# Graph network of SAGE, GRU, GIN and GAT layers over edges

A Trainium2 kernel in raw Bass, and a series of changes to it. Each change is traced through the code, then its result is given.

The kernel runs SAGE, GRU, GIN and GAT layers on a graph of 3125 nodes and 100000 edges, with node features kept in SBUF as 25 tiles of 128 columns. Dense stages are cut into seven column blocks ordered by the `piece` semaphores, and whole stages are ordered by `turn`. GIN and GAT edge passes walk 220 steps of 512 edges: the sync engine loads edge data into rings, gpsimd gathers source rows, the tensor engine projects and scatters through one-hot matrices, and the scalar and vector engines make the one-hots, scores and sums. The first GIN pass also turns each step's one-hots, copies them into two staging buffers and stores them to DRAM, and the GAT passes load them back into `OHT` and `OHTB`. Large buffers such as `hr`, `w1` and `w2` are reused between stages, so counted semaphore waits decide when a slot may be overwritten.

## The inputs

The reference program's inputs, by name, type and shape:

~~~text
x: float32 [3125, 128]
src: int32 [100000]
dst: int32 [100000]
edge_attr_16: float32 [100000, 16]
edge_attr_32: float32 [100000, 32]
edge_type_9: int32 [100000]
L0_gnn_Wl1: float32 [128, 128]
L0_gnn_bl1: float32 [128]
L0_gnn_Wr1: float32 [128, 128]
L0_gnn_Wl2: float32 [128, 128]
L0_gnn_bl2: float32 [128]
L0_gnn_Wr2: float32 [128, 128]
L1_gnn_W_msg: float32 [128, 128]
L1_gnn_b_msg: float32 [128]
L1_gnn_edge_embed: float32 [9, 128]
L1_gnn_W_ih: float32 [384, 128]
L1_gnn_W_hh: float32 [384, 128]
L1_gnn_b_ih: float32 [384]
L1_gnn_b_hh: float32 [384]
L2_gnn_vn_emb: float32 [1, 128]
L2_gnn_conv_edge_w: float32 [3, 16, 128]
L2_gnn_conv_edge_b: float32 [3, 128]
L2_gnn_conv_w1: float32 [3, 128, 256]
L2_gnn_conv_b1: float32 [3, 256]
L2_gnn_conv_w2: float32 [3, 256, 128]
L2_gnn_conv_b2: float32 [3, 128]
L2_gnn_bn_gamma: float32 [3, 128]
L2_gnn_bn_beta: float32 [3, 128]
L2_gnn_vn_w1: float32 [2, 128, 256]
L2_gnn_vn_b1: float32 [2, 256]
L2_gnn_vn_g1: float32 [2, 256]
L2_gnn_vn_be1: float32 [2, 256]
L2_gnn_vn_w2: float32 [2, 256, 128]
L2_gnn_vn_b2: float32 [2, 128]
L2_gnn_vn_g2: float32 [2, 128]
L2_gnn_vn_be2: float32 [2, 128]
L3_gnn_Wl0: float32 [128, 128]
L3_gnn_bl0: float32 [128]
L3_gnn_Wr0: float32 [128, 128]
L3_gnn_br0: float32 [128]
L3_gnn_We0: float32 [32, 128]
L3_gnn_att0: float32 [4, 32]
L3_gnn_b0: float32 [128]
L3_gnn_g0: float32 [128]
L3_gnn_be0: float32 [128]
L3_gnn_Wl1: float32 [128, 128]
L3_gnn_bl1: float32 [128]
L3_gnn_Wr1: float32 [128, 128]
L3_gnn_br1: float32 [128]
L3_gnn_We1: float32 [32, 128]
L3_gnn_att1: float32 [4, 32]
L3_gnn_b1: float32 [128]
L3_gnn_g1: float32 [128]
L3_gnn_be1: float32 [128]
L3_gnn_Wl2: float32 [128, 128]
L3_gnn_bl2: float32 [128]
L3_gnn_Wr2: float32 [128, 128]
L3_gnn_br2: float32 [128]
L3_gnn_We2: float32 [32, 128]
L3_gnn_att2: float32 [1, 128]
L3_gnn_b2: float32 [128]
L3_gnn_g2: float32 [128]
L3_gnn_be2: float32 [128]
~~~

## The kernel

This version passes the check below. Parts that the changes do not touch are left out, as marked.

~~~python
import concourse.bass as bass
from concourse import mybir
from contextlib import ExitStack
F32, I32 = mybir.dt.float32, mybir.dt.int32
ALU, ACT, AX = mybir.AluOpType, mybir.ActivationFunctionType, mybir.AxisListType
P = 128
D = 128
N, E = 3125, 100000
TILES = -(-N // P)
NP = TILES * P
CH = 4
GE = CH * P
GROUPS = -(-E // GE)
CHUNKS = GROUPS * CH
EP = GROUPS * GE
STEPS = GROUPS + TILES - 1
RING = 8
PEEL = 12
NSG = STEPS + 4
NSP = STEPS + 12
BF16, F16 = mybir.dt.bfloat16, mybir.dt.float16
TYPES = 9
CROWS = GROUPS // 2
BIG = 1e30
EPS = 1e-5
INV = (1.0 + EPS) ** -0.5
COLS = [(a, min(512, NP - a)) for a in range(0, NP, 512)]
DVE_SHARE, ACT_SHARE = 72, 96
AHEAD = 7
HALF = NP // 2
CB = 8
GROUPS_B = CHUNKS // CB
STEPS_B = GROUPS_B + TILES - 1
COUNTED = NP + TYPES + 1
BLOCKS = [range(4 * b, min(4 * b + 4, TILES)) for b in range(-(-TILES // 4))]
BANKS = len(BLOCKS)
assert (STEPS - PEEL) % (2 * RING) == 0 and NSG % (2 * RING) == 0 and CHUNKS % CROWS == 0
VEC_COLS = ["L2_gnn_vn_emb", "L2_gnn_conv_b1", "L2_gnn_conv_b2", "L2_gnn_bn_gamma", "L2_gnn_bn_beta", "L2_gnn_vn_b1",
            "L2_gnn_vn_g1", "L2_gnn_vn_be1", "L2_gnn_vn_b2", "L2_gnn_vn_g2", "L2_gnn_vn_be2", "L1_gnn_b_ih", "L1_gnn_b_hh",
            "L3_gnn_g0", "L3_gnn_be0", "L3_gnn_g1", "L3_gnn_be1"]
VEC_ROWS = (["L0_gnn_bl1", "L0_gnn_bl2", "L3_gnn_g2", "L3_gnn_be2"]
            + [f"L3_gnn_{v}{l}" for l in range(3) for v in ("bl", "br", "att", "b")])
def stages():
    whole = lambda *names: [(*n, False) for n in names]
    pieces = lambda *names: [(*n, True) for n in names]
    def norm(name):
        return pieces(("dve", f"{name} norm stats"), ("act", f"{name} norm root"), ("dve", f"{name} norm out"))
# ... lines 48 to 52 left out
    for l in (1, 2):
        yield from whole(("dve", f"sage {l} edges"))
        yield from pieces(("pe", f"sage {l} neighbours"), ("dve", f"sage {l} mean"), ("pe", f"sage {l} self"),
                          ("dve", f"sage {l} add"), ("act", f"sage {l} relu"))
        if l == 2:
            yield from norm("sage")
        yield from pieces(("pe", f"sage {l} transpose"), ("act", f"sage {l} transposed"))
    yield from whole(("dve", "gru edges"))
    yield from pieces(("pe", "gru messages"), ("act", "gru messages out"), ("pe", "gru r"), ("act", "gru r gate"),
                      ("pe", "gru hn"), ("dve", "gru hn gated"), ("pe", "gru in"), ("dve", "gru in add"),
# ... lines 63 to 66 left out
    for l in range(3):
        yield from pieces(("pe", f"gin {l} rows"), ("act", f"gin {l} rows out"))
        yield from whole(("dve", f"gin {l} edges"))
        if l < 2:
            yield from whole(("pe", f"gin {l} virtual up"), ("act", f"gin {l} virtual up out"),
# ... lines 72 to 78 left out
    for l in range(3):
        yield from pieces(("pe", f"gat {l} transpose"), ("act", f"gat {l} transposed"), ("pe", f"gat {l} left"),
# ... lines 81 to 83 left out
                          ("act", f"gat {l} right part 2"))
        yield from whole(("dve", f"gat {l} edges"))
        yield from norm(f"gat {l}")
    yield from pieces(("dve", "gat 2 affine"), ("act", "gat 2 relu"))
    yield from norm("last")
ORDER = list(stages())
ENGINE = {name: engine for engine, name, _ in ORDER}
TURNS = {name: sum(not s[2] for s in ORDER[:k]) for k, (_, name, _) in enumerate(ORDER)}
PIECES = {name: sum(s[2] for s in ORDER[:k]) for k, (_, name, _) in enumerate(ORDER)}
def build(nc, a, out):
    ctx = ExitStack()
    with ctx:
        def sb(name, shape, dt=F32):
            return ctx.enter_context(nc.sbuf_tensor(name, shape, dt))
        def sem(name):
            return ctx.enter_context(nc.semaphore(name))
# ... lines 100 to 102 left out
        hr = sb("hr", [P, NP])
        w1 = sb("w1", [P, NP])
        w2 = sb("w2", [P, NP])
        xrb = sb("xrb", [P, TILES * 3 * D], BF16)
        right_parts = xrb[:, :].rearrange("p (t k f) -> p k t f", k=3, f=D)
        xr = xrb[:, :].bitcast(F32)
        cnt = xr[0:TYPES + 1, :]
        rdeg = sb("rdeg", [P, TILES])
        halves = sb("halves", [P, TILES, 6])
        st = sb("st", [P, TILES, 2])
        root, rstd = sb("root", [P, TILES]), sb("rstd", [P, TILES])
        eps = sb("eps", [P, 1])
        rden = sb("rden", [P, TILES, 4])
        mx = sb("mx", [P, TILES * 4])
        ident = sb("ident", [P, P])
        iota_d = sb("iota_d", [P, P])
        iota_t = sb("iota_t", [P, TYPES])
        iota_s = sb("iota_s", [P, NSP])
        pcol = sb("pcol", [P, 3])
        ones = sb("ones", [P, P])
        selcnt = sb("selcnt", [TYPES + 1, 1])
        ends, endi, past_g = hr[:, 2000:2000 + GROUPS], hr[0:TILES - 1, 2200:2200 + GROUPS].bitcast(I32), \
            hr[:, 2400:2400 + GROUPS]
        past, gstep = hr[:, 2600:2600 + NSP], hr[:, 2900:2900 + NSP]
        gl = sb("gl", [P, 1])
        past_b, tstep_b = hr[:, 1100:1100 + STEPS_B], hr[:, 1300:1300 + STEPS_B]
        gl_b = sb("gl_b", [P, 1])
        keep = sb("keep", [P, STEPS_B])
        first_node = sb("first_node", [P, STEPS_B])
        tile_b = sb("tile_b", [1, STEPS_B], I32)
        group_b = sb("group_b", [1, STEPS_B], I32)
# ... lines 134 to 144 left out
        dloc = sb("dloc", [P, NSP * CH])
        last = sb("last", [P, NSP * CH])
        src_g = sb("src_g", [P, CHUNKS + 2 * CH], I32)
        taken_g = sb("taken_g", [1, GROUPS])
        taken_i = sb("taken_i", [1, GROUPS], I32)
        need_i = sb("need_i", [1, NSP], I32)
        slot_i = sb("slot_i", [1, NSP], I32)
        RW = CHUNKS // CROWS * P
        rows_i = hr[0:CROWS, 0:RW].bitcast(I32)
        rows_f = w2[0:CROWS, 0:RW]
        pen = w2[0:CROWS, RW:2 * RW]
        arena = sb("rows_and_onehots", [P, 2 * RING * CH * D])
        Gall = arena[:, 0:RING * CH * D]
        G = [Gall[:, i * CH * D:(i + 1) * CH * D] for i in range(RING)]
        OH = [arena[:, (RING + i) * CH * P:(RING + i + 1) * CH * P] for i in range(RING)]
        TOHB = [sb(f"TOHB{i}", [P, CB, TYPES + 1], BF16) for i in range(2)]
        local_dst = [sb(f"local_dst{i}", [P, CB]) for i in range(2)]
        SOH = [x[:, i * HALF:(i + 1) * HALF].bitcast(BF16) for x in (w2, hr, ht, agg) for i in range(2)]
        OHB8 = [xr[:, i * CB * P // 2:(i + 1) * CB * P // 2].bitcast(BF16) for i in range(2)]
        far8 = xr[:, CB * P:2 * CB * P]
        counts = [arena[:, i * COUNTED:(i + 1) * COUNTED] for i in range(2)]
        by_target = [w1[:, :], w2[:, :]]
        by_source = [arena[:, 0:NP], arena[:, NP:2 * NP], hr[:, :]]
        ADJ = [w1[:, :], w2[:, :], arena[:, 0:NP], arena[:, NP:2 * NP]]
        ea1 = [sb(f"ea1{i}", [65, P]) for i in range(4)]
        pn = [sb(f"pn{i}", [16, P]) for i in range(RING)]
        ea4 = [hr[:, i * P:(i + 1) * P] for i in range(RING)]
        WT = [hr[:, RING * P + i * CH * 132:RING * P + (i + 1) * CH * 132] for i in range(2)]
        spare = [w[:, k * 512:(k + 1) * 512] for w in (w1, w2) for k in range(6)]
        rows = spare[0:RING]
        OHT, msg, lk = spare[0:RING], spare[RING:RING + 2], spare[RING + 2:RING + 4]
        far = hr[:, 2080:2080 + CH * P]
        OHTB = ([hr[:, 2592 + i * 256:2592 + (i + 1) * 256].bitcast(BF16) for i in range(2)]
# ... lines 178 to 181 left out
        score = [sb(f"score{i}", [P, 16]) for i in range(4)]
        scanned = sb("scanned", [20, P])
        segrhs = sb("segrhs", [P, CH * 5])
        segout = [sb(f"segout{i}", [P, CH * 5]) for i in range(2)]
# ... lines 186 to 200 left out
        W = {}
# ... lines 202 to 211 left out
        ps = ctx.enter_context(nc.psum_tensor("ps", [P, 4096], F32))
        def bank(i, n=512, p=P):
            return ps[0:p, 512 * i:512 * i + n]
        table = nc.dram_tensor("node_table", (NP, D), F32, kind="Internal").ap()
        adjacency = nc.dram_tensor("adjacency", (TILES * P, NP), F32, kind="Internal").ap()
        adjacency_t = nc.dram_tensor("adjacency_turned", (TILES * P, NP), F32, kind="Internal").ap()
        onehots32 = nc.dram_tensor("turned_onehots_f32", (NSG * P, CH * P), F32, kind="Internal").ap()
        onehots16 = nc.dram_tensor("turned_onehots_bf16", (NSG * P, CH * P), BF16, kind="Internal").ap()
        pen_rows = nc.dram_tensor("penalty_rows", (GROUPS * 16, P), F32, kind="Internal").ap()
        turn = sem("turn")
        piece = [sem(f"piece{p}") for p in range(len(COLS))]
        loaded = sem("loaded")
        lists_in = sem("lists_in")
        stored = sem("stored")
        dlink = sem("dlink")
        alink = sem("alink")
        plink = sem("plink")
        fcopy = sem("fcopy")
        n_loads, n_lists = len(loads) + 1, 6
        gathered = [sem(f"gathered{q}") for q in range(RING)]
        edge_rows_in = [sem(f"edge_rows{q}") for q in range(RING)]
        pairs_begun = sem("pairs_begun")
        lists_made, groups_landed = sem("lists_made"), sem("groups_landed")
        source_onehot, source_used = sem("source_onehot"), sem("source_used")
        local_targets, far_targets, target_onehot = sem("local_targets"), sem("far_targets"), sem("target_onehot")
        bank_counted, bank_added, counts_out = sem("bank_counted"), sem("bank_added"), sem("counts_out")
        blocks_turned, blocks_copied, turned_stored = sem("blocks_turned"), sem("blocks_copied"), sem("turned_stored")
        counts_in = [sem(f"counts_in{i}") for i in range(len(ADJ))]
        summed_up, sums_out = sem("summed_up"), sem("sums_out")
        onehots_turned, onehots_copied = sem("onehots_turned"), sem("onehots_copied")
        onehots_stored = [sem(f"onehots_stored{i}") for i in range(2)]
        ALL_STORED = [32 * (STEPS // 2 + NSG - STEPS), 32 * (STEPS // 2)]
        PARTS = BANKS + 1
        FLUSH = 32
        FIRST_IN = [16 * len(range(i, TILES, 2)) if i < 2 else 0 for i in range(len(ADJ))]
        before = dict(rows=0, listed=0, gathered=[0] * RING)
        def sems(name, *kinds, rows=0):
            d = {k: sem(f"{name}_{k}") for k in ("onehot", "scattered", "added", *kinds)}
            d["gathered"], d["gathered before"] = gathered, list(before["gathered"])
            used = [-(-(GROUPS - q) // RING) for q in range(RING)]
            d["landed"], d["passes before"] = groups_landed, len(EDGES)
            before["gathered"] = [b + 16 * CH * k for b, k in zip(before["gathered"], used)]
            d["listed"], d["listed before"] = lists_made, before["listed"]
            before["listed"] += GROUPS // 2 + 1
            if rows:
                d["edge_data"], d["rows"], d["rows before"] = edge_rows_in, rows, before["rows"]
                before["rows"] += 16 * rows * NSG // RING
            EDGES.append(name)
            return d
        EDGES = []
        SUMS = ("sage 2 edges", "gru edges")
        GIN = [sems(f"gin {l} edges", "projected", "summed", "rectified", rows=1) for l in range(3)]
        GAT = [sems(f"gat {l} edges", "projected", "summed", "leaky", "attended", "score",
                    "score_t", "scanned", "scan_back", "seg_rhs", "seg_max", "seg_out", "chunk_max", "step_max",
                    "new_max", "max_drop", "kept",
                    "far", "scale", "max_of_edge", "delta", "fall", "weight", "weighted", "rescaled", rows=4)
               for l in range(3)]
        ALL = [*GIN, *GAT]
        HEADS = [4, 4, 1]
        def begin(eng, name):
            if TURNS[name]:
                eng.wait_ge(turn, TURNS[name])
            if PIECES[name]:
                for p in range(len(COLS)):
                    eng.wait_ge(piece[p], PIECES[name])
# ... lines 277 to 283 left out
        STORES = 16 * 4
        PASS_TABLES = (*[f"gin {l} edges" for l in range(3)],
                       *[f"gat {l} edges" for l in range(3)])
        IN_TABLE = {name: STORES + 16 * len(COLS) * (k + 1) for k, name in enumerate(PASS_TABLES)}
        block = ctx.enter_context(nc.Block())
        def held(eng, semaphore, value):
            if not (isinstance(value, int) and value < 1):
                eng.wait_ge(semaphore, value)
        def on(s):
            return not isinstance(s, int) or s >= 0
        def walk(eng, body, ahead=0, rounds=1, each_turn=None):
            for s in range(-ahead, PEEL):
                body(s, s % RING)
            span = rounds * RING
            with eng.Fori(0, (STEPS - PEEL) // span) as j:
                if each_turn:
                    each_turn()
                for k in range(PEEL, PEEL + span):
                    body(j * span + k, k % RING)
        def rows_landed(s, u, S):
            n = S["rows"]
            return (s - u) * (16 * n // RING) + (16 * n + S["rows before"])
# ... lines 306 to 311 left out
        def columns_of(b):
            return slice(BLOCKS[b][0] * P, (BLOCKS[b][-1] + 1) * P)
        @block.sync
        def _(sp):
# ... lines 316 to 318 left out
                sp.dma_start(idx_in[:, k, :], a[name]).then_inc(lists_in, 16)
            sp.dma_start(rows_i[:, :], a["dst_rows"].rearrange("(p k) e -> p (k e)", p=CROWS)).then_inc(lists_in, 16)
            sp.dma_start(res[:, :].rearrange("p (t f) -> p t f", f=D),
                         a["x"].rearrange("(t p) f -> p t f", p=P)).then_inc(loaded, 16)
            for dst, src in loads:
                sp.dma_start(dst, src).then_inc(loaded, 16)
            def store(made, x, dst):
                for p, (c, w) in enumerate(COLS):
                    sp.wait_ge(piece[p], PIECES[made] + 1)
                    t = c // P
                    sp.dma_start(dst[t * P:t * P + w].rearrange("(t p) f -> p t f", p=P),
                                 x[:, c:c + w].rearrange("p (t f) -> p t f", f=D)).then_inc(stored, 16)
            def store_turned(s, u):
                row = s * P if isinstance(s, int) else sp.snap(s * P)
                held(sp, onehots_copied, s + 1)
                for to, staged in ((onehots32, turned32), (onehots16, turned16)):
                    sp.dma_start(to[bass.ds(row, P), :], staged[u % 2]).then_inc(onehots_stored[u % 2], 16)
            def edge_rows(S, l_at, depth, parts, then=None):
                sp.wait_ge(stored, IN_TABLE[l_at])
                def load(s, u):
                    g = sp.value_load(group_i[0:1, bass.ds(s, 1)], min_val=0, max_val=GROUPS - 1)
                    held(sp, S["projected"], s - depth + 1)
                    if "scanned" in S:
                        held(sp, S["scanned"], s - depth + 1)
                    parts(g, u, s)
                    if then:
                        then(s, u)
                for u in range(RING):
                    load(u, u)
                with sp.Fori(1, NSG // RING) as j:
                    for u in range(RING):
                        load(j * RING + u, u)
            sp.wait_ge(turn, TURNS["step order"] + 1)
            pen_dst = pen_rows.rearrange("(p k h c) e -> h p k (c e)", k=2, h=4, c=CH)
            for h in range(4):
                sp.dma_start(pen_dst[h], pen.rearrange("p (k x) -> p k x", k=2)).then_inc(stored, 16)
            begin(sp, "adjacency")
            sp.sem_inc(counts_out, 1)
            for t in range(TILES):
                steps, at = STEPS_B, (STEPS_B - 1) % 2 * COUNTED
# ... lines 359 to 364 left out
                sp.dma_start(type_counts[:, t * (TYPES + 1):(t + 1) * (TYPES + 1)],
                             arena[:, bass.ds(at + NP, TYPES + 1)]).then_inc(counts_out, 16)
            begin(sp, "sage 1 edges")
            sp.wait_ge(counts_out, FLUSH * TILES + 1)
            for t in range(TILES + 1):
                if t < TILES:
                    held(sp, blocks_turned, BANKS * (t - 1))
                    sp.dma_start(by_target[t % 2], adjacency[t * P:(t + 1) * P, :]).then_inc(counts_in[t % 2], 16)
                if t > 0:
# ... lines 374 to 376 left out
            for k, name in enumerate(SUMS):
                begin(sp, name)
                for t in range(TILES):
                    i = k * TILES + t
                    held(sp, summed_up, TILES + i - len(ADJ) + 1 if i >= len(ADJ) else 0)
                    sp.dma_start(ADJ[i % len(ADJ)], adjacency_t[t * P:(t + 1) * P, :]).then_inc(counts_in[i % len(ADJ)], 16)
            for l in range(3):
                store(f"gin {l} rows out", hr, table)
                def gin_parts(g, u, s, l=l):
                    sp.dma_start(ea1[u % 4][0:64, :], a["ea16"][bass.ds(g * 64, 64), :]).then_inc(GIN[l]["edge_data"][u], 16)
                def turned_parts(s, u):
                    if not isinstance(s, int) or s >= 6:
                        store_turned(s - 6, u - 6)
                edge_rows(GIN[l], f"gin {l} edges", 4, gin_parts, turned_parts if l == 0 else None)
                if l == 0:
                    for s in range(NSG - 6, STEPS):
                        store_turned(s, s)
                    for s in range(STEPS, NSG):
                        for to, staged in ((onehots32, turned32), (onehots16, turned16)):
                            sp.dma_start(to[s * P:(s + 1) * P, :], staged[0]).then_inc(onehots_stored[0], 16)
            for l in range(3):
                store(f"gat {l} left out", hr, table)
                H = HEADS[l]
                begin(sp, f"gat {l} edges")
                if l == 0:
                    for i in range(2):
                        sp.wait_ge(onehots_stored[i], ALL_STORED[i])
                def gat_parts(g, u, s, l=l, H=H):
                    sp.dma_start(ea4[u][:, :], a["ea32"][bass.ds(g * P, P), :]).then_inc(GAT[l]["edge_data"][u], 16)
                    sp.dma_start(pn[u][0:CH * H, :],
                                 pen_rows[bass.ds(g * 16, CH * H), :]).then_inc(GAT[l]["edge_data"][u], 16)
                    for of, to in ((onehots16, OHTB[u % 4]), (onehots32, OHT[u])):
                        sp.dma_start(to, of[bass.ds(s * P, P), :]).then_inc(GAT[l]["edge_data"][u], 16)
                edge_rows(GAT[l], f"gat {l} edges", 4, gat_parts)
            for p, (c, w) in enumerate(COLS):
                sp.wait_ge(piece[p], PIECES["last norm out"] + 1)
                if c + w <= N:
                    sp.dma_start(out[c:c + w].rearrange("(t p) f -> p t f", p=P),
                                 res[:, c:c + w].rearrange("p (t f) -> p t f", f=D)).then_inc(stored, 16)
                else:
                    assert w == P
                    sp.dma_start(out[c:N], res[0:N - c, c:c + w]).then_inc(stored, 16)
            sp.wait_ge(stored, IN_TABLE["gat 2 edges"] + 16 * len(COLS))
        @block.gpsimd
        def _(pool):
# ... lines 422 to 427 left out
            for m in (ident, ones, selcnt):
                pool.memset(m[:, :], 0.0 if m is not ones else 1.0).then_inc(plink, 1)
                n += 1
            pool.memset(eps[:, :], EPS)
# ... lines 432 to 449 left out
            def order_fields(s):
                g = pool.value_load(group_i[0:1, bass.ds(s, 1)], min_val=0, max_val=GROUPS - 1)
                pool.tensor_copy(fields[:, bass.ds(s * 16, 16)], packed[:, bass.ds(g * 16, 16)]).then_inc(fcopy, 1)
# ... lines 453 to 456 left out
            for S, name in zip(ALL, EDGES):
                pool.wait_ge(stored, IN_TABLE[name])
                def list_rows(k, slot, S=S):
                    pool.tensor_copy(idx8[slot][:, :], src_g[:, bass.ds(k * 2 * CH, 2 * CH)]).then_inc(S["listed"], 1)
# ... lines 461 to 467 left out
                def announce(k, slot, S=S):
                    for part in range(2):
                        q = (2 * slot + part) % RING
                        pool.wait_ge(S["gathered"][q], (k * 2 + (part - q)) * (16 * CH // RING)
                                     + (16 * CH + S["gathered before"][q]))
                    pool.sem_inc(S["landed"], 2)
                def fetch_groups(k, slot, S=S, list_rows=list_rows, fetch_rows=fetch_rows, announce=announce):
                    if not (isinstance(k, int) and k < RING // 2):
                        done = pool.value_load(taken_i[0:1, bass.ds(k * 2 + (1 - RING), 1)], min_val=1, max_val=STEPS)
                        pool.wait_ge(S["weighted"] if "weighted" in S else S["summed"], done)
                        pool.sem_inc(pairs_begun, 1)
                    pool.wait_ge(S["listed"], k + (1 + S["listed before"]))
# ... lines 480 to 495 left out
        def _(act):
            n = 0
            def stage(name):
                assert ENGINE[name] == "act"
                begin(act, name)
            def pieces(name):
                assert ENGINE[name] == "act"
                return by_piece(act, name)
            def root_of(name):
                for p, _, ts in pieces(name):
                    act.activation(root[:, ts.start:ts.stop], st[:, ts.start:ts.stop, 1], ACT.Sqrt,
                                   bias=eps[:, 0:1]).then_inc(piece[p], 1)
            def out_of_psum(name, dst, func=ACT.Copy, **more):
                for p, cs, _ in pieces(name):
                    if func == ACT.Copy:
                        act.copy(dst[:, cs], ps[:, cs]).then_inc(piece[p], 1)
                    else:
                        act.activation(dst[:, cs], ps[:, cs], func, **more).then_inc(piece[p], 1)
            def order_fields(s):
                g = act.value_load(group_i[0:1, bass.ds(s, 1)], min_val=0, max_val=GROUPS - 1)
                act.copy(fields[:, bass.ds(s * 16, 16)], packed[:, bass.ds(g * 16, 16)]).then_inc(fcopy, 1)
            act.wait_ge(turn, TURNS["step order"])
            with act.Fori(0, ACT_SHARE // 8) as j:
                for k in range(8):
                    order_fields(j * 8 + (DVE_SHARE + k))
            begin(act, "adjacency")
            def target_onehots(s, u):
                act.wait_ge(local_targets, s + 1)
                held(act, target_onehot, s)
                for c in range(CB):
                    act.activation(far8[:, c * P:(c + 1) * P], iota_d[:, :], ACT.Abs, scale=-1.0,
                                   bias=local_dst[u][:, c:c + 1]).then_inc(far_targets, 1)
                act.wait_ge(far_targets, s * CB + CB)
                held(act, bank_counted, s * PARTS - PARTS)
                act.activation(OHB8[u], far8, ACT.Relu, scale=-1.0, bias=1.0).then_inc(target_onehot, 1)
            by_twos(act, target_onehots)
            out_of_psum("x transposed", ht)
            begin(act, "type counts out")
            for c, w in COLS:
                m = act.copy(cnt[:, c:c + w], ps[0:TYPES + 1, c:c + w])
            m.then_inc(turn, 1)
            begin(act, "sage 1 edges")
            for t in range(TILES):
                if t >= 3:
# ... lines 540 to 553 left out
            out_of_psum("gru r gate", w1, ACT.Sigmoid, bias=gbias[:, 0:1])
            for p, cs, _ in pieces("gru n"):
                act.activation(w1[:, cs], w1[:, cs], ACT.Tanh, bias=W["col_L1_gnn_b_ih"][:, 2:3]).then_inc(piece[p], 1)
            out_of_psum("gru z gate", w2, ACT.Sigmoid, bias=gbias[:, 1:2])
            root_of("gru norm root")
            out_of_psum("gru transposed", ht, ACT.Identity, bias=vn[:, 0:1])
            for l in range(3):
                out_of_psum(f"gin {l} rows out", hr)
                S = GIN[l]
                begin(act, f"gin {l} edges")
                def rectify(s, u, S=S):
                    act.wait_ge(S["summed"], s + 1)
                    act.activation(rows[u], rows[u], ACT.Relu).then_inc(S["rectified"], 1)
                def copy_turned(s, u):
                    act.wait_ge(onehots_turned, s + 1)
                    held(act, onehots_stored[u % 2], (s - u % 2) * 16)
                    act.copy(turned32[u % 2], bank(4 + u % 2))
                    act.copy(turned16[u % 2], bank(4 + u % 2)).then_inc(onehots_copied, 1)
                def body(s, u, rectify=rectify, copies=l == 0):
                    rectify(s + 1, (u + 1) % RING)
                    if copies and on(s - 1):
                        copy_turned(s - 1, u - 1)
                rectify(0, 0)
                walk(act, body, rounds=13)
                if l == 0:
                    copy_turned(STEPS - 1, STEPS - 1)
                    for i in range(2):
                        act.wait_ge(onehots_stored[i], ALL_STORED[i])
                if l < 2:
                    stage(f"gin {l} virtual up out")
                    for k in range(2):
                        v = act.activation(vm[:, k:k + 1], ps[:, 512 * k:512 * k + 1], ACT.Relu,
                                           scale=vs1[:, 2 * l + k:2 * l + k + 1], bias=vb1[:, 2 * l + k:2 * l + k + 1])
                    v.then_inc(turn, 1)
                    stage(f"gin {l} virtual down out")
                    act.activation(vt[:, :], ps[:, 0:1], ACT.Relu, scale=vs2[:, l:l + 1],
                                   bias=vb2[:, l:l + 1]).then_inc(turn, 1)
                for k in range(2):
                    out_of_psum(f"gin {l} up {k} out", w2 if k == 0 else hr, ACT.Relu,
                                bias=W["col_L2_gnn_conv_b1"][:, 2 * l + k:2 * l + k + 1])
                out_of_psum(f"gin {l} down out", w1, ACT.Relu if l < 2 else ACT.Identity,
                            scale=bnv[:, 2 * l:2 * l + 1], bias=bnv[:, 2 * l + 1:2 * l + 2])
            root_of("gin norm root")
            for l in range(3):
                H = HEADS[l]
                C = D // H
                S = GAT[l]
                if l == 0:
                    out_of_psum("gat 0 transposed", ht)
                else:
                    out_of_psum(f"gat {l} transposed", ht, ACT.Relu, scale=W[f"col_L3_gnn_g{l - 1}"][:, 0:1],
                                bias=W[f"col_L3_gnn_be{l - 1}"][:, 0:1])
                for k in range(3):
                    for p, cs, ts in pieces(f"gat {l} right part {k}"):
                        act.copy(right_parts[:, k, ts.start:ts.stop],
                                 w1[:, cs].rearrange("p (t f) -> p t f", f=D)).then_inc(piece[p], 1)
                begin(act, f"gat {l} edges")
                act.wait_ge(stored, IN_TABLE[f"gat {l} edges"])
                def body(s, u, S=S, H=H, C=C, KH=CH * H):
                    if on(s):
                        act.wait_ge(S["max_drop"], s + 1)
                        act.activation(scl[u % 2][:, 0:H], mdif[u % 2][:, 0:H], ACT.Exp).then_inc(S["scale"], 1)
                        act.wait_ge(S["delta"], s + 1)
                        act.activation(fall[:, 0:KH], delta[:, 0:KH], ACT.Relu, scale=-1.0).then_inc(S["fall"], 1)
                        act.wait_ge(S["fall"], s + 1)
                        wt = WT[u % 2][:, 0:KH * (C + 1)].rearrange("p (k c) -> p k c", c=C + 1)
                        act.activation(wt[:, :, C], fall[:, 0:KH], ACT.Exp, scale=-1.0).then_inc(S["weight"], 1)
                    if on(s + 2):
                        act.wait_ge(S["seg_max"], s + 3)
                        act.copy(segout[u % 2][:, 0:CH * (H + 1)], bank(5, CH * (H + 1))).then_inc(S["seg_out"], 1)
                    held(act, S["onehot"], s + AHEAD)
                    for c in range(CH):
                        act.activation(far[:, c * P:(c + 1) * P], iota_d[:, :], ACT.Abs, scale=-1.0,
                                       bias=dloc[:, bass.ds((s + AHEAD) * CH + c, 1)]).then_inc(S["far"], 1)
                    act.wait_ge(S["far"], (s + AHEAD + 1) * CH)
                    held(act, S["scattered"], s)
                    act.activation(OH[(u + AHEAD) % RING][:, :], far, ACT.Relu, scale=-1.0,
                                   bias=1.0).then_inc(S["onehot"], 1)
# ... lines 632 to 637 left out
        def _(pe):
            def stage(name):
                assert ENGINE[name] == "pe"
                begin(pe, name)
            def pieces(name):
                assert ENGINE[name] == "pe"
                return by_piece(pe, name)
# ... lines 645 to 696 left out
            def turn_tile(t):
                pe.wait_ge(counts_in[t % 2], 16 * (t // 2 + 1))
                for b in range(BANKS):
# ... lines 700 to 703 left out
                    m.then_inc(blocks_turned, 1)
            def sum_tile(to, x, adj):
                for j in range(TILES):
                    m = pe.matmul(to, x[:, j * P:(j + 1) * P], adj[:, j * P:(j + 1) * P],
# ... lines 708 to 738 left out
            for l in range(3):
                transpose_all(f"gin {l} rows", ht)
                S = GIN[l]
# ... lines 742 to 749 left out
                def body(s, u, S=S, project=project, turns=l == 0):
                    project(s + 1, (u + 1) % RING)
                    pe.wait_ge(S["onehot"], s + 1)
                    pe.wait_ge(S["rectified"], s + 1)
                    scatter(s, u, S).then_inc(S["scattered"], 1)
                    if turns:
                        held(pe, onehots_copied, s - 1)
                        for c in range(CH):
                            m = pe.transpose(bank(4 + u % 2)[:, c * P:(c + 1) * P], OH[u][:, c * P:(c + 1) * P], ident[:, :])
                        m.then_inc(onehots_turned, 1)
                walk(pe, body, rounds=13)
                if l < 2:
# ... lines 762 to 777 left out
            for l in range(3):
                H = HEADS[l]
                C = D // H
                KH = CH * H
                S = GAT[l]
# ... lines 783 to 800 left out
                def body(s, u, S=S, H=H, C=C, KH=KH, project=project):
                    if on(s):
                        pe.wait_ge(S["new_max"], s + 1)
                        for c in range(CH):
                            m = pe.matmul(max_of_edge[:, c * H:(c + 1) * H], OHT[u][:, c * P:(c + 1) * P],
                                          mnew[:, 0:H], start=True, stop=True)
                        m.then_inc(S["max_of_edge"], 1)
                    if on(s + 2):
                        pe.wait_ge(S["scanned"], s + 3)
                        pe.matmul(scan_back, scanned[0:KH + CH, :], ident[0:KH + CH, 0:KH + CH], start=True,
                                  stop=True).then_inc(S["scan_back"], 1)
                    if on(s + 4):
                        project(s + 4, (u + 4) % RING)
                    if on(s + 2):
                        pe.wait_ge(S["onehot"], s + 3)
                        pe.wait_ge(S["seg_rhs"], s + 3)
                        held(pe, S["seg_out"], s + 2)
                        for c in range(CH):
                            m = pe.matmul(seg_max[:, c * (H + 1):(c + 1) * (H + 1)],
                                          OH[(u + 2) % RING][:, c * P:(c + 1) * P],
                                          segrhs[:, c * (H + 1):(c + 1) * (H + 1)], start=True, stop=True)
                        m.then_inc(S["seg_max"], 1)
                    if on(s + 3):
                        pe.wait_ge(S["score"], s + 4)
                        pe.transpose(score_t, score[(u + 3) % 4][:, 0:KH], ident[:, :]).then_inc(S["score_t"], 1)
                    if on(s):
                        pe.wait_ge(S["weighted"], s + 1)
                        held(pe, S["added"], s)
                        for c in range(CH):
                            m = pe.matmul(sums, OH[u][:, c * P:(c + 1) * P],
                                          WT[u % 2][:, c * H * (C + 1):(c + 1) * H * (C + 1)],
                                          start=(c == 0), stop=(c == CH - 1))
                        m.then_inc(S["scattered"], 1)
                walk(pe, body, AHEAD, rounds=13)
        @block.vector
        def _(dve):
# ... lines 837 to 842 left out
            def stage(name):
                assert ENGINE[name] == "dve"
                begin(dve, name)
            def pieces(name):
                assert ENGINE[name] == "dve"
                return by_piece(dve, name)
            def tiled(x):
                return x.rearrange("p (t f) -> p t f", f=D)
            def per_row(name, n):
                return W[name][:, None, :].to_broadcast([P, n, D])
# ... lines 853 to 867 left out
            def one_hot(s, u, S):
                dve.tensor_tensor(OH[u][:, :].rearrange("p (c d) -> p c d", d=P),
                                  dloc[:, bass.ds(s * CH, CH)][:, :, None].to_broadcast([P, CH, P]),
                                  targets[:, None, :].to_broadcast([P, CH, P]), ALU.is_equal).then_inc(S["onehot"], 1)
            def finish(S):
                dve.wait_ge(S["landed"], GROUPS * (1 + S["passes before"]))
                for q in range(RING):
                    if "rows" in S:
                        dve.wait_ge(S["edge_data"][q], rows_landed(NSG - RING + q, q, S))
                dve.wait_ge(S["added"], STEPS)
                dve.sem_inc(turn, 1)
            stage("step tables 1")
# ... lines 880 to 918 left out
            def chunks(x):
                return x.rearrange("p (g c) -> p g c", c=CH)
# ... lines 921 to 928 left out
            def order_fields(s):
                g = dve.value_load(group_i[0:1, bass.ds(s, 1)], min_val=0, max_val=GROUPS - 1)
                dve.tensor_copy(fields[:, bass.ds(s * 16, 16)], packed[:, bass.ds(g * 16, 16)]).then_inc(fcopy, 1)
# ... lines 932 to 935 left out
            def stepped(x):
                return x[:, :].rearrange("p (s c) -> p s c", c=CH)
# ... lines 938 to 947 left out
            V = {k[7:]: W["col_" + k] for k in VEC_COLS if k[:2] == "L2"}
# ... lines 949 to 1044 left out
            for l in range(3):
                S = GIN[l]
# ... lines 1047 to 1061 left out
                def body(s, u, S=S, add_term=add_term):
                    one_hot(s + 1, (u + 1) % RING, S)
                    add_term(s + 1, (u + 1) % RING)
                    add_sums(s, u, S)
                walk(dve, body, rounds=13)
                dve.wait_ge(S["rectified"], STEPS + 1)
                if l == 0:
                    dve.wait_ge(onehots_copied, STEPS)
                dve.wait_ge(S["added"], STEPS)
                finish(S)
                if l < 2:
# ... lines 1073 to 1088 left out
            for l in range(3):
                H = HEADS[l]
                C = D // H
                KH = CH * H
                HC = H * (C + 1)
                S = GAT[l]
# ... lines 1095 to 1112 left out
                def load_tile(s, u):
                    dve.reg_load(tile_of[u], tile_i[0:1, bass.ds(s, 1)])
                def tile_at(u):
                    return dve.snap(tile_of[u], min_val=0, max_val=TILES - 1)
                def by_chunk(x, heads_first=False):
                    return x.rearrange("p (h c) -> p c h" if heads_first else "p (c h) -> p c h", c=CH)
# ... lines 1119 to 1124 left out
                def step_max(s, u):
                    dve.wait_ge(S["chunk_max"], s + 1)
                    dve.tensor_reduce(smx[:, 0:H], sval[:, 0:KH].rearrange("p (c h) -> p h c", c=CH), AX.X,
                                      ALU.max).then_inc(S["step_max"], 1)
# ... lines 1129 to 1134 left out
                def max_drop(s, u):
                    dve.wait_ge(S["new_max"], s + 1)
                    dve.tensor_tensor(mdif[u % 2][:, 0:H], tile_max[0], mnew[:, 0:H],
                                      ALU.subtract).then_inc(S["max_drop"], 1)
                def keep_max(s, u):
                    dve.wait_ge(S["max_drop"], s + 1)
                    dve.tensor_scalar(tile_max[0], mnew[:, 0:H], 1.0, None, ALU.mult).then_inc(S["kept"], 1)
                needed = {}
                def load_slot(s, u):
                    dve.reg_load(slot_of[u], slot_i[0:1, bass.ds(s, 1)])
                def rows_of_step(u):
                    at = dve.snap(slot_of[u], min_val=0, max_val=(RING - 1) * CH * D)
                    return Gall[:, bass.ds(at, CH * D)]
                def load_need(s, u):
                    needed[u] = dve.value_load(need_i[0:1, bass.ds(s, 1)], min_val=1, max_val=GROUPS)
# ... lines 1150 to 1154 left out
                def scan(s, u):
                    dve.wait_ge(S["score_t"], s + 1)
                    dve.tensor_tensor_scan(out=scanned[0:KH, :], data0=pn[u][0:KH, :], data1=score_t, initial=-BIG,
                                           op0=ALU.add, op1=ALU.max).then_inc(S["scanned"], 1)
                def leak(s, u):
                    dve.wait_ge(S["summed"], s + 1)
                    dve.scalar_tensor_tensor(out=lk[u % 2], in0=msg[u % 2], scalar=0.2, in1=msg[u % 2], op0=ALU.mult,
                                             op1=ALU.max).then_inc(S["leaky"], 1)
                def attend(s, u):
                    dve.wait_ge(S["leaky"], s + 1)
                    x = lk[u % 2].rearrange("p (c f) -> p c f", f=D)
                    dve.tensor_tensor(x, x, att[:, None, :].to_broadcast([P, CH, D]), ALU.mult).then_inc(S["attended"], 1)
# ... lines 1167 to 1171 left out
                def below_max(s, u):
                    dve.wait_ge(S["max_of_edge"], s + 1)
                    dve.tensor_tensor(by_chunk(delta[:, 0:KH]), by_chunk(score[u % 4][:, 0:KH], True),
                                      by_chunk(max_of_edge), ALU.subtract).then_inc(S["delta"], 1)
# ... lines 1176 to 1202 left out
                def body(s, u):
                    for work, k in closing:
                        if on(s - 1 + k):
                            work(s - 1 + k, (u - 1 + k) % RING)
                        if work in fetches:
                            fetch, k = fetches[work]
                            if on(s + k):
                                fetch(s + k, (u + k) % RING)
                    for work, k in begins:
                        if on(s + k):
                            work(s + k, (u + k) % RING)
# ... lines 1214 to 1218 left out
                for k, more in (("projected", 4), ("onehot", AHEAD), ("seg_out", 2),
                                ("score_t", 3), ("scan_back", 2)):
                    dve.wait_ge(S[k], STEPS + more)
                finish(S)
                av = agg[:, 0:TILES * HC].rearrange("p (t h c) -> p t h c", h=H, c=C + 1)
# ... lines 1224 to 1243 left out
def kernel(**inputs):
# ... lines 1245 to 1249 left out
    def pad(v, n, fill):
        return np.concatenate([v, np.full((n - len(v),) + v.shape[1:], fill, v.dtype)])
    def columns(v):
        return v.reshape(CHUNKS, P).T
# ... lines 1254 to 1276 left out
    host["L2_conv_edge"] = np.concatenate([np.concatenate([blocks(inp["L2_gnn_conv_edge_w"][l]),
                                                           np.tile(inp["L2_gnn_conv_edge_b"][l], CH)[None]])
# ... lines 1279 to 1289 left out
    for name, v in host.items():
        v = np.ascontiguousarray(v)
        arrays[f"in_{name}"] = v
        args[name] = nc.dram_tensor(f"in_{name}", v.shape, mybir.dt.from_np(v.dtype), kind="ExternalInput").ap()
    out = nc.dram_tensor("out", (N, D), F32, kind="ExternalOutput").ap()
# ... lines 1295 to 1298 left out
~~~

## The check

Each version is built for the chip and then run in the instruction-level simulator with its race detector on. The run must end, and the outputs must be finite and agree with the reference within bounds. A version can fail by a data race (a PSUM bank conflict among them), a semaphore race, a deadlock, NaN or inf, wrong values, a read of memory that it has not written, or a refusal by the build. The simulator fills memory that was never written with NaN and refuses most reads of bytes that still belong to an earlier tile.

## Change 1, to the kernel above

~~~diff
--- before.py
+++ after.py
@@ -238,9 +238,8 @@
         blocks_turned, blocks_copied, turned_stored = sem("blocks_turned"), sem("blocks_copied"), sem("turned_stored")
         counts_in = [sem(f"counts_in{i}") for i in range(len(ADJ))]
         summed_up, sums_out = sem("summed_up"), sem("sums_out")
-        onehots_turned, onehots_copied = sem("onehots_turned"), sem("onehots_copied")
-        onehots_stored = [sem(f"onehots_stored{i}") for i in range(2)]
-        ALL_STORED = [32 * (STEPS // 2 + NSG - STEPS), 32 * (STEPS // 2)]
+        onehots_turned, onehots_copied, onehots_stored = (sem("onehots_turned"), sem("onehots_copied"),
+                                                          sem("onehots_stored"))
         PARTS = BANKS + 1
         FLUSH = 32
         FIRST_IN = [16 * len(range(i, TILES, 2)) if i < 2 else 0 for i in range(len(ADJ))]
@@ -332,7 +331,7 @@
                 row = s * P if isinstance(s, int) else sp.snap(s * P)
                 held(sp, onehots_copied, s + 1)
                 for to, staged in ((onehots32, turned32), (onehots16, turned16)):
-                    sp.dma_start(to[bass.ds(row, P), :], staged[u % 2]).then_inc(onehots_stored[u % 2], 16)
+                    sp.dma_start(to[bass.ds(row, P), :], staged[u % 2]).then_inc(onehots_stored, 16)
             def edge_rows(S, l_at, depth, parts, then=None):
                 sp.wait_ge(stored, IN_TABLE[l_at])
                 def load(s, u):
@@ -393,14 +392,12 @@
                         store_turned(s, s)
                     for s in range(STEPS, NSG):
                         for to, staged in ((onehots32, turned32), (onehots16, turned16)):
-                            sp.dma_start(to[s * P:(s + 1) * P, :], staged[0]).then_inc(onehots_stored[0], 16)
+                            sp.dma_start(to[s * P:(s + 1) * P, :], staged[0]).then_inc(onehots_stored, 16)
             for l in range(3):
                 store(f"gat {l} left out", hr, table)
                 H = HEADS[l]
-                begin(sp, f"gat {l} edges")
                 if l == 0:
-                    for i in range(2):
-                        sp.wait_ge(onehots_stored[i], ALL_STORED[i])
+                    sp.wait_ge(onehots_stored, 32 * NSG)
                 def gat_parts(g, u, s, l=l, H=H):
                     sp.dma_start(ea4[u][:, :], a["ea32"][bass.ds(g * P, P), :]).then_inc(GAT[l]["edge_data"][u], 16)
                     sp.dma_start(pn[u][0:CH * H, :],
@@ -566,7 +563,7 @@
                     act.activation(rows[u], rows[u], ACT.Relu).then_inc(S["rectified"], 1)
                 def copy_turned(s, u):
                     act.wait_ge(onehots_turned, s + 1)
-                    held(act, onehots_stored[u % 2], (s - u % 2) * 16)
+                    held(act, onehots_stored, (s - 1) * 32)
                     act.copy(turned32[u % 2], bank(4 + u % 2))
                     act.copy(turned16[u % 2], bank(4 + u % 2)).then_inc(onehots_copied, 1)
                 def body(s, u, rectify=rectify, copies=l == 0):
@@ -577,8 +574,7 @@
                 walk(act, body, rounds=13)
                 if l == 0:
                     copy_turned(STEPS - 1, STEPS - 1)
-                    for i in range(2):
-                        act.wait_ge(onehots_stored[i], ALL_STORED[i])
+                    act.wait_ge(onehots_stored, 32 * NSG)
                 if l < 2:
                     stage(f"gin {l} virtual up out")
                     for k in range(2):
~~~

The change merges the two `onehots_stored` semaphores into one with recomputed wait values, and removes the sync engine's `begin` before each GAT edge pass. Two things are to be checked: whether `onehots_stored` at `(s - 1) * 32` proves that both stores from the staging buffers `copy_turned` overwrites have landed, and whether earlier accesses to `w1` and `w2` precede the first `OHT` loads.

Each `store_turned` adds 32 to `onehots_stored`, 16 per DMA. `copy_turned(2, 2)` overwrites the staging buffers of step 0 after waiting for (2 - 1) * 32 = 32. Before that wait, `copy_turned(1, 1)` has raised `onehots_copied` to 2, which lets `store_turned(1, 1)` issue two more DMAs on the same semaphore. Four DMAs can then be in flight. The Trainium skill, in "DMA: Bandwidth & Descriptors", states that each engine a DMA runs on posts its own +1, and that a 128-partition transfer runs on all 16. Eight engines that have finished all four DMAs supply 8 * 4 = 32 while the other eight are still reading step 0 from `turned32[0]`. The value 32 therefore does not prove that step 0's stores have landed, and the wait is a semaphore race.

`OHT[0]` is `w1[:, 0:512]`, which the right-part copies on the scalar engine read. Without `begin`, the sync engine waits on pieces only through `gat {l} left out`, so this is a second fault. It lies in the GAT passes; `copy_turned` runs in the first GIN pass, so the semaphore race is met first.

Verdict: it fails with a semaphore race.

Result: the version failed with a semaphore race.

~~~text
SemaphoreRace: Activation (I-10515) waits for semaphore $153 onehots_stored >= 32, which can be met by SP (I-1292) (incremented it to 16), SP (I-1293) (incremented it to 32) and also by SP (I-1312) (incremented it to 48), SP (I-1313) (incremented it to 64): on hardware the wait may pass after either.
~~~

## Change 2, to the kernel above

~~~diff
--- before.py
+++ after.py
@@ -238,9 +238,9 @@
         blocks_turned, blocks_copied, turned_stored = sem("blocks_turned"), sem("blocks_copied"), sem("turned_stored")
         counts_in = [sem(f"counts_in{i}") for i in range(len(ADJ))]
         summed_up, sums_out = sem("summed_up"), sem("sums_out")
-        onehots_turned, onehots_copied = sem("onehots_turned"), sem("onehots_copied")
-        onehots_stored = [sem(f"onehots_stored{i}") for i in range(2)]
-        ALL_STORED = [32 * (STEPS // 2 + NSG - STEPS), 32 * (STEPS // 2)]
+        onehots_turned, onehots_copied, onehots_stored = (sem("onehots_turned"), sem("onehots_copied"),
+                                                          sem("onehots_stored"))
+        rows_begun = sem("rows_begun")
         PARTS = BANKS + 1
         FLUSH = 32
         FIRST_IN = [16 * len(range(i, TILES, 2)) if i < 2 else 0 for i in range(len(ADJ))]
@@ -331,15 +331,16 @@
             def store_turned(s, u):
                 row = s * P if isinstance(s, int) else sp.snap(s * P)
                 held(sp, onehots_copied, s + 1)
+                sp.sem_inc(rows_begun, 1)
                 for to, staged in ((onehots32, turned32), (onehots16, turned16)):
-                    sp.dma_start(to[bass.ds(row, P), :], staged[u % 2]).then_inc(onehots_stored[u % 2], 16)
+                    sp.dma_start(to[bass.ds(row, P), :], staged[u % 2]).then_inc(onehots_stored, 16)
             def edge_rows(S, l_at, depth, parts, then=None):
                 sp.wait_ge(stored, IN_TABLE[l_at])
                 def load(s, u):
                     g = sp.value_load(group_i[0:1, bass.ds(s, 1)], min_val=0, max_val=GROUPS - 1)
                     held(sp, S["projected"], s - depth + 1)
                     if "scanned" in S:
-                        held(sp, S["scanned"], s - depth + 1)
+                        held(sp, S["scanned"], s - RING + 1)
                     parts(g, u, s)
                     if then:
                         then(s, u)
@@ -393,14 +394,12 @@
                         store_turned(s, s)
                     for s in range(STEPS, NSG):
                         for to, staged in ((onehots32, turned32), (onehots16, turned16)):
-                            sp.dma_start(to[s * P:(s + 1) * P, :], staged[0]).then_inc(onehots_stored[0], 16)
+                            sp.dma_start(to[s * P:(s + 1) * P, :], staged[0]).then_inc(onehots_stored, 16)
             for l in range(3):
                 store(f"gat {l} left out", hr, table)
                 H = HEADS[l]
-                begin(sp, f"gat {l} edges")
                 if l == 0:
-                    for i in range(2):
-                        sp.wait_ge(onehots_stored[i], ALL_STORED[i])
+                    sp.wait_ge(onehots_stored, 32 * NSG)
                 def gat_parts(g, u, s, l=l, H=H):
                     sp.dma_start(ea4[u][:, :], a["ea32"][bass.ds(g * P, P), :]).then_inc(GAT[l]["edge_data"][u], 16)
                     sp.dma_start(pn[u][0:CH * H, :],
@@ -566,7 +565,7 @@
                     act.activation(rows[u], rows[u], ACT.Relu).then_inc(S["rectified"], 1)
                 def copy_turned(s, u):
                     act.wait_ge(onehots_turned, s + 1)
-                    held(act, onehots_stored[u % 2], (s - u % 2) * 16)
+                    held(act, onehots_stored, (s - 1) * 32)
                     act.copy(turned32[u % 2], bank(4 + u % 2))
                     act.copy(turned16[u % 2], bank(4 + u % 2)).then_inc(onehots_copied, 1)
                 def body(s, u, rectify=rectify, copies=l == 0):
@@ -577,8 +576,7 @@
                 walk(act, body, rounds=13)
                 if l == 0:
                     copy_turned(STEPS - 1, STEPS - 1)
-                    for i in range(2):
-                        act.wait_ge(onehots_stored[i], ALL_STORED[i])
+                    act.wait_ge(onehots_stored, 32 * NSG)
                 if l < 2:
                     stage(f"gin {l} virtual up out")
                     for k in range(2):
~~~

The change merges the `onehots_stored` semaphores, adds a `rows_begun` increment, waits on `scanned` for step `s - RING`, and drops the sync engine's GAT `begin`. Two things are to be checked: whether the buffers `gat_parts` fills are free of earlier stages' accesses at its first loads, and whether `onehots_stored` at `(s - 1) * 32` proves that the stores of step `s - 2` have landed.

The first `load` of a GAT pass holds `projected` at -3 and `scanned` at -7, and `held` skips both. `IN_TABLE` covers the DMAs that read `hr`, under `ea4`. `OHT[0]`, though, is `w1[:, 0:512]`, which the scalar engine's right-part copies read for block 0. `gat {l} right part 2` stands last before `gat {l} edges`, while the sync engine's piece waits end at `gat {l} left out`. The fill of `OHT[0]` is unordered against those reads: one fault, in a GAT pass.

`copy_turned` runs earlier, in GIN pass 0. At step 2 it waits for 32, the total of step 0's two stores, and then rewrites `turned32[0]`. `copy_turned(1, 1)` already raised `onehots_copied` to 2, so step 1's two stores may be running and adding 32 to the same count. The 16 increments of each of these 128-row DMAs come one from each engine; eight engines through with four DMAs give 32, with eight still inside step 0. `sp.sem_inc(rows_begun, 1)` marks a store's start and proves no landing. This semaphore race is met first.

Verdict: it fails with a semaphore race.

Result: the version failed with a semaphore race.

~~~text
SemaphoreRace: Activation (I-10539) waits for semaphore $153 onehots_stored >= 32, which can be met by SP (I-1293) (incremented it to 16), SP (I-1294) (incremented it to 32) and also by SP (I-1314) (incremented it to 48), SP (I-1315) (incremented it to 64): on hardware the wait may pass after either.
~~~

## Change 3, to the kernel above

~~~diff
--- before.py
+++ after.py
@@ -339,7 +339,7 @@
                     g = sp.value_load(group_i[0:1, bass.ds(s, 1)], min_val=0, max_val=GROUPS - 1)
                     held(sp, S["projected"], s - depth + 1)
                     if "scanned" in S:
-                        held(sp, S["scanned"], s - depth + 1)
+                        held(sp, S["scanned"], s - RING + 1)
                     parts(g, u, s)
                     if then:
                         then(s, u)
~~~

The change makes the edge-row loads wait on `scanned` for step `s - RING` instead of step `s - depth`, leaving the wait on `projected` alone. Two things are to be checked: whether the last readers of `pn[u]`, `ea4[u]`, `OHTB[u % 4]` and `OHT[u]` are done when `gat_parts` refills them, and whether the sync engine has registers for both wait values in every unrolled `load`.

`pn[u]` has eight slots, so the load of step s replaces step s - 8. Its reader is `scan`, with `data0=pn[u][0:KH, :]`, which adds 1 to `scanned` per step; a count of s - 7 means steps 0 to s - 8 are scanned. The other buffers rest on `projected` at s - 3. PE's body for step s - 8 issues the `max_of_edge` matmuls on `OHT[u]` before `project` for step s - 4, and the Trainium skill's TensorE page states that matmuls complete in program order. The projections counted include step s - 4, which used `OHTB[u % 4]`, and step s - 8, which used `ea4[u]`. The last load, s = 223, asks `scanned` for 216; PE's own wait reaches 222.

In the loop the two wait values are j * 8 + u - 3 and j * 8 + u - 7, twelve distinct values over eight loads. Four of them serve a `projected` wait and, four loads later, a `scanned` wait. PE's GAT body, unrolled to 104 steps by `rounds=13`, waits on s through s + 4, over a hundred loop-dependent values. The kernel above builds with them, so such values do not each keep a register, and the twelve fit.

Verdict: it passes the check.

Result: the version passed the check.
